# Double-buffering the first group of layer-1 operand tiles in the DLRM interaction kernel, with a semaphore for the second copy

A Trainium2 kernel in raw Bass, reviewed for correctness before it was run.

## The reference

~~~python
import numpy as np
import jax
import jax.numpy as jnp
def _softmax(x, axis=-1):
    return jax.nn.softmax(x, axis=axis)
def _gelu(x):
    return jax.nn.gelu(x, approximate=True)
def _silu(x):
    return jax.nn.silu(x)
def _sigmoid(x):
    return jax.nn.sigmoid(x)
def _layernorm(x, axis=-1, eps=1e-05):
    m = jnp.mean(x, axis=axis, keepdims=True)
    v = jnp.var(x, axis=axis, keepdims=True)
    return (x - m) / jnp.sqrt(v + eps)
def _scatter_add(tgt, idx, src, axis=0):
    return tgt.at[idx].add(src)
def _segment_sum(src, seg, n):
    return jax.ops.segment_sum(src, seg, n)
kernel_name = 'mk_dlrm_tower_d1_rec_r8_845043'
def setup_inputs(seed: int=0):
    np.random.seed(seed)
    _w = jnp.asarray
    def _rec_inputs():
        import jax
        import jax.numpy as jnp
        _tk = jax.random.key(seed)
        dense_ctx = jax.random.normal(jax.random.fold_in(_tk, 190), (512, 16), jnp.float32)
        ids = jnp.stack([jax.random.randint(jax.random.fold_in(_tk, 200 + f), (512,), 0, v, jnp.int32) for f, v in enumerate([1000, 1000, 1250, 1000, 1000, 125000, 125000, 1000, 1000, 125000, 12500, 125000, 1250, 1000, 12500, 1000, 1250, 125000, 12500, 125000, 1000, 1000, 1000, 1000, 1000, 1000, 1000, 125000, 1000, 12500, 1250, 1000, 125000, 1000, 1250, 125000, 12500, 1250, 1250])], axis=1)
        tbl_0 = 0.05 * jax.random.normal(jax.random.fold_in(_tk, 500 + 0), (1000, 16), jnp.float32)
        tbl_1 = 0.05 * jax.random.normal(jax.random.fold_in(_tk, 500 + 1), (1000, 16), jnp.float32)
        tbl_2 = 0.05 * jax.random.normal(jax.random.fold_in(_tk, 500 + 2), (1250, 16), jnp.float32)
        tbl_3 = 0.05 * jax.random.normal(jax.random.fold_in(_tk, 500 + 3), (1000, 16), jnp.float32)
        tbl_4 = 0.05 * jax.random.normal(jax.random.fold_in(_tk, 500 + 4), (1000, 16), jnp.float32)
        tbl_5 = 0.05 * jax.random.normal(jax.random.fold_in(_tk, 500 + 5), (125000, 16), jnp.float32)
        tbl_6 = 0.05 * jax.random.normal(jax.random.fold_in(_tk, 500 + 6), (125000, 16), jnp.float32)
        tbl_7 = 0.05 * jax.random.normal(jax.random.fold_in(_tk, 500 + 7), (1000, 16), jnp.float32)
        tbl_8 = 0.05 * jax.random.normal(jax.random.fold_in(_tk, 500 + 8), (1000, 16), jnp.float32)
        tbl_9 = 0.05 * jax.random.normal(jax.random.fold_in(_tk, 500 + 9), (125000, 16), jnp.float32)
        tbl_10 = 0.05 * jax.random.normal(jax.random.fold_in(_tk, 500 + 10), (12500, 16), jnp.float32)
        tbl_11 = 0.05 * jax.random.normal(jax.random.fold_in(_tk, 500 + 11), (125000, 16), jnp.float32)
        tbl_12 = 0.05 * jax.random.normal(jax.random.fold_in(_tk, 500 + 12), (1250, 16), jnp.float32)
        tbl_13 = 0.05 * jax.random.normal(jax.random.fold_in(_tk, 500 + 13), (1000, 16), jnp.float32)
        tbl_14 = 0.05 * jax.random.normal(jax.random.fold_in(_tk, 500 + 14), (12500, 16), jnp.float32)
        tbl_15 = 0.05 * jax.random.normal(jax.random.fold_in(_tk, 500 + 15), (1000, 16), jnp.float32)
        tbl_16 = 0.05 * jax.random.normal(jax.random.fold_in(_tk, 500 + 16), (1250, 16), jnp.float32)
        tbl_17 = 0.05 * jax.random.normal(jax.random.fold_in(_tk, 500 + 17), (125000, 16), jnp.float32)
        tbl_18 = 0.05 * jax.random.normal(jax.random.fold_in(_tk, 500 + 18), (12500, 16), jnp.float32)
        tbl_19 = 0.05 * jax.random.normal(jax.random.fold_in(_tk, 500 + 19), (125000, 16), jnp.float32)
        tbl_20 = 0.05 * jax.random.normal(jax.random.fold_in(_tk, 500 + 20), (1000, 16), jnp.float32)
        tbl_21 = 0.05 * jax.random.normal(jax.random.fold_in(_tk, 500 + 21), (1000, 16), jnp.float32)
        tbl_22 = 0.05 * jax.random.normal(jax.random.fold_in(_tk, 500 + 22), (1000, 16), jnp.float32)
        tbl_23 = 0.05 * jax.random.normal(jax.random.fold_in(_tk, 500 + 23), (1000, 16), jnp.float32)
        tbl_24 = 0.05 * jax.random.normal(jax.random.fold_in(_tk, 500 + 24), (1000, 16), jnp.float32)
        tbl_25 = 0.05 * jax.random.normal(jax.random.fold_in(_tk, 500 + 25), (1000, 16), jnp.float32)
        tbl_26 = 0.05 * jax.random.normal(jax.random.fold_in(_tk, 500 + 26), (1000, 16), jnp.float32)
        tbl_27 = 0.05 * jax.random.normal(jax.random.fold_in(_tk, 500 + 27), (125000, 16), jnp.float32)
        tbl_28 = 0.05 * jax.random.normal(jax.random.fold_in(_tk, 500 + 28), (1000, 16), jnp.float32)
        tbl_29 = 0.05 * jax.random.normal(jax.random.fold_in(_tk, 500 + 29), (12500, 16), jnp.float32)
        tbl_30 = 0.05 * jax.random.normal(jax.random.fold_in(_tk, 500 + 30), (1250, 16), jnp.float32)
        tbl_31 = 0.05 * jax.random.normal(jax.random.fold_in(_tk, 500 + 31), (1000, 16), jnp.float32)
        tbl_32 = 0.05 * jax.random.normal(jax.random.fold_in(_tk, 500 + 32), (125000, 16), jnp.float32)
        tbl_33 = 0.05 * jax.random.normal(jax.random.fold_in(_tk, 500 + 33), (1000, 16), jnp.float32)
        tbl_34 = 0.05 * jax.random.normal(jax.random.fold_in(_tk, 500 + 34), (1250, 16), jnp.float32)
        tbl_35 = 0.05 * jax.random.normal(jax.random.fold_in(_tk, 500 + 35), (125000, 16), jnp.float32)
        tbl_36 = 0.05 * jax.random.normal(jax.random.fold_in(_tk, 500 + 36), (12500, 16), jnp.float32)
        tbl_37 = 0.05 * jax.random.normal(jax.random.fold_in(_tk, 500 + 37), (1250, 16), jnp.float32)
        tbl_38 = 0.05 * jax.random.normal(jax.random.fold_in(_tk, 500 + 38), (1250, 16), jnp.float32)
        _rk = jax.random.fold_in(_tk, 7)
        W_top1 = 0.0693375 * jax.random.normal(jax.random.fold_in(_tk, 801), (208, 512), jnp.float32)
        W_top2 = 0.0441942 * jax.random.normal(jax.random.fold_in(_tk, 802), (512, 256), jnp.float32)
        W_top3 = 0.0625 * jax.random.normal(jax.random.fold_in(_tk, 803), (256, 1), jnp.float32)
        b_top1 = jnp.zeros((512,), jnp.float32)
        b_top2 = jnp.zeros((256,), jnp.float32)
        return (dense_ctx, ids, tbl_0, tbl_1, tbl_2, tbl_3, tbl_4, tbl_5, tbl_6, tbl_7, tbl_8, tbl_9, tbl_10, tbl_11, tbl_12, tbl_13, tbl_14, tbl_15, tbl_16, tbl_17, tbl_18, tbl_19, tbl_20, tbl_21, tbl_22, tbl_23, tbl_24, tbl_25, tbl_26, tbl_27, tbl_28, tbl_29, tbl_30, tbl_31, tbl_32, tbl_33, tbl_34, tbl_35, tbl_36, tbl_37, tbl_38, W_top1, b_top1, W_top2, b_top2, W_top3)
    dense_ctx, ids, tbl_0, tbl_1, tbl_2, tbl_3, tbl_4, tbl_5, tbl_6, tbl_7, tbl_8, tbl_9, tbl_10, tbl_11, tbl_12, tbl_13, tbl_14, tbl_15, tbl_16, tbl_17, tbl_18, tbl_19, tbl_20, tbl_21, tbl_22, tbl_23, tbl_24, tbl_25, tbl_26, tbl_27, tbl_28, tbl_29, tbl_30, tbl_31, tbl_32, tbl_33, tbl_34, tbl_35, tbl_36, tbl_37, tbl_38, W_top1, b_top1, W_top2, b_top2, W_top3 = _rec_inputs()
    def _L0_rec_setup():
        import jax, jax.numpy as jnp
        import numpy as np
        key = jax.random.key(seed)
        k1, k2, k3 = jax.random.split(key, 3)
        B, F0, D = (1024, 39, 16)
        L = 128
        hash_x = jax.random.normal(k1, (B, F0, D), dtype=jnp.float32)
        W0 = jax.random.normal(k2, (F0 * F0, L), dtype=jnp.float32) * 0.05
        W1 = jax.random.normal(k3, (F0 * (L // 2), L), dtype=jnp.float32) * 0.05
        return {'hash_x': hash_x, 'W0': W0, 'W1': W1}
    _L0_rec_all = _L0_rec_setup()
    _L0_rec_in = {k: v for k, v in _L0_rec_all.items() if k in ('W0', 'W1')}
    del _L0_rec_all
    return {'dense_ctx': dense_ctx, 'ids': ids, 'tbl_0': tbl_0, 'tbl_1': tbl_1, 'tbl_2': tbl_2, 'tbl_3': tbl_3, 'tbl_4': tbl_4, 'tbl_5': tbl_5, 'tbl_6': tbl_6, 'tbl_7': tbl_7, 'tbl_8': tbl_8, 'tbl_9': tbl_9, 'tbl_10': tbl_10, 'tbl_11': tbl_11, 'tbl_12': tbl_12, 'tbl_13': tbl_13, 'tbl_14': tbl_14, 'tbl_15': tbl_15, 'tbl_16': tbl_16, 'tbl_17': tbl_17, 'tbl_18': tbl_18, 'tbl_19': tbl_19, 'tbl_20': tbl_20, 'tbl_21': tbl_21, 'tbl_22': tbl_22, 'tbl_23': tbl_23, 'tbl_24': tbl_24, 'tbl_25': tbl_25, 'tbl_26': tbl_26, 'tbl_27': tbl_27, 'tbl_28': tbl_28, 'tbl_29': tbl_29, 'tbl_30': tbl_30, 'tbl_31': tbl_31, 'tbl_32': tbl_32, 'tbl_33': tbl_33, 'tbl_34': tbl_34, 'tbl_35': tbl_35, 'tbl_36': tbl_36, 'tbl_37': tbl_37, 'tbl_38': tbl_38, 'W_top1': W_top1, 'b_top1': b_top1, 'W_top2': W_top2, 'b_top2': b_top2, 'W_top3': W_top3, 'L0_rec_W0': _L0_rec_in['W0'], 'L0_rec_W1': _L0_rec_in['W1']}
def reference(dense_ctx, ids, tbl_0, tbl_1, tbl_2, tbl_3, tbl_4, tbl_5, tbl_6, tbl_7, tbl_8, tbl_9, tbl_10, tbl_11, tbl_12, tbl_13, tbl_14, tbl_15, tbl_16, tbl_17, tbl_18, tbl_19, tbl_20, tbl_21, tbl_22, tbl_23, tbl_24, tbl_25, tbl_26, tbl_27, tbl_28, tbl_29, tbl_30, tbl_31, tbl_32, tbl_33, tbl_34, tbl_35, tbl_36, tbl_37, tbl_38, W_top1, b_top1, W_top2, b_top2, W_top3, L0_rec_W0, L0_rec_W1):
    import jax
    import jax.numpy as jnp
    def _L0_rec_ref(hash_x, W0, W1):
        import jax, jax.numpy as jnp
        import numpy as np
        x0 = hash_x
        B, F0, D = x0.shape
        L = W0.shape[1]
        z0 = jnp.einsum('bid,bjd->bdij', x0, x0).reshape(B, D, F0 * F0)
        cur0 = jax.nn.relu(jnp.einsum('bdk,kl->bld', z0, W0))
        next_h, direct0 = jnp.split(cur0, 2, axis=1)
        Fk = next_h.shape[1]
        z1 = jnp.einsum('bid,bjd->bdij', x0, next_h).reshape(B, D, F0 * Fk)
        cur1 = jax.nn.relu(jnp.einsum('bdk,kl->bld', z1, W1))
        result = jnp.concatenate([direct0, cur1], axis=1)
        return jnp.sum(result, axis=-1)
    e = jnp.stack([tbl_0[ids[:, 0]], tbl_1[ids[:, 1]], tbl_2[ids[:, 2]], tbl_3[ids[:, 3]], tbl_4[ids[:, 4]], tbl_5[ids[:, 5]], tbl_6[ids[:, 6]], tbl_7[ids[:, 7]], tbl_8[ids[:, 8]], tbl_9[ids[:, 9]], tbl_10[ids[:, 10]], tbl_11[ids[:, 11]], tbl_12[ids[:, 12]], tbl_13[ids[:, 13]], tbl_14[ids[:, 14]], tbl_15[ids[:, 15]], tbl_16[ids[:, 16]], tbl_17[ids[:, 17]], tbl_18[ids[:, 18]], tbl_19[ids[:, 19]], tbl_20[ids[:, 20]], tbl_21[ids[:, 21]], tbl_22[ids[:, 22]], tbl_23[ids[:, 23]], tbl_24[ids[:, 24]], tbl_25[ids[:, 25]], tbl_26[ids[:, 26]], tbl_27[ids[:, 27]], tbl_28[ids[:, 28]], tbl_29[ids[:, 29]], tbl_30[ids[:, 30]], tbl_31[ids[:, 31]], tbl_32[ids[:, 32]], tbl_33[ids[:, 33]], tbl_34[ids[:, 34]], tbl_35[ids[:, 35]], tbl_36[ids[:, 36]], tbl_37[ids[:, 37]], tbl_38[ids[:, 38]]], axis=1)
    z = _L0_rec_ref(e, L0_rec_W0, L0_rec_W1)
    z = z.reshape(z.shape[0], -1)
    h = jnp.concatenate([z, dense_ctx], axis=1)
    h = jnp.maximum(h @ W_top1 + b_top1, 0.0)
    h = jnp.maximum(h @ W_top2 + b_top2, 0.0)
    y = h @ W_top3
    return y
_drawn_inputs = setup_inputs
def setup_inputs(seed=0):
    import zlib
    import numpy as np
    out = dict(_drawn_inputs(seed))
    spreads = {'b_top1': (0.0, 0.8), 'b_top2': (0.0, 0.453)}
    factors = {'tbl_0': 8.0,
     'tbl_1': 8.0,
     'tbl_2': 8.0,
     'tbl_3': 8.0,
     'tbl_4': 8.0,
     'tbl_5': 8.0,
     'tbl_6': 8.0,
     'tbl_7': 8.0,
     'tbl_8': 8.0,
     'tbl_9': 8.0,
     'tbl_10': 8.0,
     'tbl_11': 8.0,
     'tbl_12': 8.0,
     'tbl_13': 8.0,
     'tbl_14': 8.0,
     'tbl_15': 8.0,
     'tbl_16': 8.0,
     'tbl_17': 8.0,
     'tbl_18': 8.0,
     'tbl_19': 8.0,
     'tbl_20': 8.0,
     'tbl_21': 8.0,
     'tbl_22': 8.0,
     'tbl_23': 8.0,
     'tbl_24': 8.0,
     'tbl_25': 8.0,
     'tbl_26': 8.0,
     'tbl_27': 8.0,
     'tbl_28': 8.0,
     'tbl_29': 8.0,
     'tbl_30': 8.0,
     'tbl_31': 8.0,
     'tbl_32': 8.0,
     'tbl_33': 8.0,
     'tbl_34': 8.0,
     'tbl_35': 8.0,
     'tbl_36': 8.0,
     'tbl_37': 8.0,
     'tbl_38': 8.0,
     'L0_rec_W1': 8.0}
    for name, (base, spread) in spreads.items():
        noise = np.random.default_rng([zlib.crc32(name.encode()), seed]).standard_normal(out[name].shape)
        drawn = base * np.exp(spread * noise) if base else spread * noise
        out[name] = jnp.asarray(drawn.astype(out[name].dtype))
    for name, factor in factors.items():
        out[name] = (out[name] * factor).astype(out[name].dtype)
    return out
~~~

## The kernel before

This version passed the check below.

~~~python
from contextlib import ExitStack
import numpy as np
import concourse.bass as bass
from concourse import mybir
ALU = mybir.AluOpType
ACT = mybir.ActivationFunctionType
F32 = mybir.dt.float32
BF16 = mybir.dt.bfloat16
I32 = mybir.dt.int32
AX_X = mybir.AxisListType.X
P = 128
F = 39
D = 16
B = 512
NF1 = 64
L = 128
PARTS = 3
XR = PARTS * F
BT = B // P
DC = 4
NC = DC * P
Q = D // DC
CH = BT * Q
SHIFTS = F // 2 + 1
T0 = -(-SHIFTS // 3)
T1 = -(-F // 2)
K0 = [F * min(3, SHIFTS - 3 * g) for g in range(T0)]
K1 = [NF1 * min(2, F - 2 * t) for t in range(T1)]
RING = 4
GROUP = 4
AHEAD = RING - 1
PER = T0 + T1
ITEMS = 1 + PER
GROUPS = T1 // GROUP
H1, H2 = 512, 256
M1, M2 = H1 // P, H2 // P
DENSE = 16
T_AT = 10
CUR1_SUM_AT, DIRECT_SUM_AT = 3, T0 + 3
H1_AT, H2_AT, Y_AT, H1_DIRECT_AT = 12, 17, 22, 25
UNROLL = Q
LOOPS = (CH - 2) // UNROLL
PART_COLS = [(0, B - P), (B - P, B)]
FIRST_FIELDS = 32
assert ITEMS % RING == 0 and (1 + T0) % RING == 0 and T1 % GROUP == 0
def spread_matrix():
    cols = [[p % F for p in range(XR)]]
    cols += [[(p % F + 3 * g + p // F) % F for p in range(K0[g])] for g in range(T0)]
    m = np.zeros((XR, 1 + T0, P), np.float32)
    for c, picks in enumerate(cols):
        for p, i in enumerate(picks):
            m[i::F, c, p] = 1.0
    return m
def tower(nc, ids, dense_t, tables, spread_c, ident_c, w0a, w0b, w1, wt1, b1, wt2, b2, wt3, out):
    with ExitStack() as ctx:
        def sb(name, shape, dt=F32):
            return ctx.enter_context(nc.sbuf_tensor(name, shape, dt))
        def bank(name):
            return ctx.enter_context(nc.psum_tensor(name, [P, NC], F32))
        def sem(name):
            return ctx.enter_context(nc.semaphore(name))
        ids_sb = sb("ids_sb", [P, BT * F], I32)
        spread = sb("spread", [XR, 1 + T0, P], BF16)
        ident = sb("ident", [P, P], BF16)
        w0_ij = sb("w0_ij", [XR, T0, L])
        w0_ji = sb("w0_ji", [XR, T0, L])
        w0_sum = sb("w0_sum", [XR, T0, L])
        w1_sb = sb("w1_sb", [P, T1, L])
        wt1_a = sb("wt1_a", [P, H1])
        wt1_b = sb("wt1_b", [P, H1])
        wt2_sb = sb("wt2_sb", [P, M1, H2])
        wt3_sb = sb("wt3_sb", [P, M2])
        b1_sb = sb("b1_sb", [P, M1])
        b2_sb = sb("b2_sb", [P, M2])
        e = sb("e", [P, BT, F * D])
        rest = sb("rest", [P, D, F])
        x_rows = nc.dram_tensor("x_rows", [2, F + 1, NC], F32, kind="Internal").ap()
        parts = sb("parts", [P, BT * D, PARTS, F], BF16)
        xp = sb("xp", [XR, Q, NC], BF16)
        x3 = sb("x3", [XR, NC])
        opnd1 = sb("opnd1", [P, T1, NC])
        hh = sb("hh", [P, 2, NC])
        prod = sb("prod", [P, RING, NC])
        direct = sb("direct", [P, NC])
        cur1 = sb("cur1", [P, NC])
        direct_q = sb("direct_q", [P, CH, P])
        cur1_q = sb("cur1_q", [P, CH, P])
        zin_a = sb("zin_a", [P, B])
        zin_b = sb("zin_b", [P, B])
        cur1_pre = sb("cur1_pre", [P, P])
        h1_sb = sb("h1_sb", [P, M1, B])
        h2_sb = sb("h2_sb", [P, M2, B])
        y_sb = sb("y_sb", [1, B])
        ring = [bank(f"ring{r}") for r in range(RING)]
        acc0 = bank("acc0")
        acc1 = bank("acc1")
        xt_ps = bank("xt_ps")
        h2_ps = [xt_ps, bank("h2_ps")]
        ids_in = sem("ids_in")
        spread_in = sem("spread_in")
        ident_in = sem("ident_in")
        w0_in = sem("w0_in")
        w1_in = sem("w1_in")
        mlp_in = sem("mlp_in")
        gathered = [sem(f"gathered{t}") for t in range(BT)]
        gathered_first = sem("gathered_first")
        split_step = sem("split_step")
        split_first = sem("split_first")
        split_done = sem("split_done")
        x_stored = sem("x_stored")
        opnd1_in = [sem(f"opnd1_in{g}") for g in range(GROUPS)]
        zeroed = sem("zeroed")
        w0_ready = sem("w0_ready")
        transposed = sem("transposed")
        xp_ready = sem("xp_ready")
        x3_spread = sem("x3_spread")
        x3_ready = sem("x3_ready")
        spread_done = sem("spread_done")
        prod_ready = sem("prod_ready")
        contracted = sem("contracted")
        h_ready = sem("h_ready")
        cur1_ready = sem("cur1_ready")
        direct_summed = sem("direct_summed")
        cur1_summed = sem("cur1_summed")
        cur1_pre_ready = sem("cur1_pre_ready")
        zin_a_ready = sem("zin_a_ready")
        zin_b_ready = sem("zin_b_ready")
        h1_mm = sem("h1_mm")
        h1_ready = sem("h1_ready")
        h2_mm = sem("h2_mm")
        h2_ready = sem("h2_ready")
        y_mm = sem("y_mm")
        y_ready = sem("y_ready")
        stored = sem("stored")
        block = ctx.enter_context(nc.Block())
        FIRST, LAST = (0, -1), (0, CH - 1)
        def chunk(c, more=0):
            return c[0] * UNROLL + (c[1] + more)
        def at(c, where):
            return isinstance(c[0], int) and c == where
        def made(c, k):
            if at(c, FIRST):
                return k
            return c[0] * (UNROLL * PER) + (T0 + c[1] * PER + k - (T0 if at(c, LAST) else 0))
        def spread_before(c, k):
            return k if at(c, FIRST) else c[0] * (UNROLL * T0) + (T0 + c[1] * T0 + k)
        def products(c):
            return range(T0) if at(c, FIRST) else range(T0, PER) if at(c, LAST) else range(PER)
        def items(c):
            return ([] if at(c, LAST) else [0]) + [k + 1 for k in products(c)]
        def split(ops, engine, t, f0, f1, done, before):
            x = e[:, t, f0 * D:f1 * D].rearrange("p (i d) -> p d i", d=D)
            high, middle, low = (parts[:, t * D:(t + 1) * D, k, f0:f1] for k in range(PARTS))
            left = rest[:, :, f0:f1]
            ops.tensor_copy(high, x).then_inc(done, 1)
            engine.wait_ge(done, before + 1)
            ops.tensor_tensor(left, x, high, ALU.subtract).then_inc(done, 1)
            engine.wait_ge(done, before + 2)
            ops.tensor_copy(middle, left).then_inc(done, 1)
            engine.wait_ge(done, before + 3)
            return ops.tensor_tensor(low, left, middle, ALU.subtract)
        def run_steps(engine, step):
            step((0, 0), (0, 1))
            with engine.Fori(0, LOOPS) as i:
                for r in range(1, 1 + UNROLL):
                    step((i, r), (i, r + 1))
            for c in range(1 + LOOPS * UNROLL, CH):
                step((0, c), (0, c + 1) if c + 1 < CH else None)
        def known_after(c, n):
            return not isinstance(c[0], int) or c[1] + n < CH
        @block.sync
        def _(sp):
            sp.dma_start(ids_sb[:, :], ids).then_inc(ids_in, 16)
            sp.dma_start(ident[:, :], ident_c).then_inc(ident_in, 16)
            sp.dma_start(spread[:, :, :], spread_c).then_inc(spread_in, 16)
            def spread_by_dma(c):
                def early(value):
                    return value if isinstance(value, int) else sp.snap(value)
                here = x_rows[(c[1] + 1) % 2]
                stored_after = early(16 * chunk(c, 2))
                used = early(made(c, T0 + GROUP))
                sp.wait_ge(x3_ready, chunk(c, 2))
                sp.dma_start(here[0:F, :], x3[0:F, :]).then_inc(x_stored, 16)
                sp.wait_ge(x_stored, stored_after)
                for g in range(GROUPS):
                    if not at(c, FIRST):
                        sp.wait_ge(prod_ready, used if g == 0 else made(c, T0 + GROUP * (g + 1)))
                    for half in range(2):
                        tiles = slice(g * GROUP, min((g + 1) * GROUP, (F - half + 1) // 2))
                        rows = here.rearrange("(t h) n -> h t n", h=2)[half, tiles, :]
                        sp.dma_start(opnd1[half * NF1:(half + 1) * NF1, tiles, :],
                                     rows.partition_broadcast(NF1)).then_inc(opnd1_in[g], 16)
            def step(c, following):
                if known_after(c, 1):
                    spread_by_dma(c)
            spread_by_dma(FIRST)
            run_steps(sp, step)
            sp.wait_ge(y_ready, len(PART_COLS))
            sp.dma_start(out, y_sb[:, :]).then_inc(stored, 16)
            sp.wait_ge(stored, 16)
        MLP_IN = 8 * 16
        @block.gpsimd
        def _(pool):
            def gather(t):
                for f in range(F):
                    pool.indirect_dma_start(
                        out=e[:, t, f * D:(f + 1) * D], out_offset=None, in_=tables[f],
                        in_offset=bass.IndirectOffsetOnAxis(
                            ap=ids_sb[:, t * F + f:t * F + f + 1], axis=0),
                    ).then_inc(gathered_first if t == 0 and f < FIRST_FIELDS else gathered[t], 16)
            pool.wait_ge(ids_in, 16)
            gather(0)
            for t in range(1, BT):
                gather(t)
                pool.wait_ge(gathered[t], 16 * F)
                pool.wait_ge(split_done, t)
                split(nc.gpsimd, pool, t, 0, F, split_step, 3 * (t - 1)).then_inc(split_done, 1)
        @block.tensor
        def _(pe):
            def transpose(c, more):
                n = chunk(c, more)
                pe.wait_ge(split_done, c[0] + ((c[1] + more) // Q + 1))
                if not at(c, FIRST) or more != 1:
                    pe.wait_ge(xp_ready, n)
                for j in range(DC):
                    lhs = parts[:, bass.ds(n * DC + j, 1), :, :].rearrange("p a k i -> p (a k i)")
                    last = nc.tensor.matmul(xt_ps[0:XR, j * P:(j + 1) * P], lhs, ident[:, :],
                                            start=True, stop=True)
                last.then_inc(transposed, 1)
            def spread_x(c, item):
                if item > T0:
                    return
                if item == 0:
                    pe.wait_ge(xp_ready, chunk(c, 2))
                if item == RING:
                    pe.wait_ge(x3_ready, chunk(c, 2))
                m = XR if item == 0 else K0[item - 1]
                nc.tensor.matmul(ring[item % RING][0:m, :], spread[:, item, 0:m],
                                 xp[:, (c[1] + 1) % Q, :],
                                 start=True, stop=True).then_inc(x3_spread if item == 0 else spread_done, 1)
            def contract(c, k):
                if k == 0 and not at(c, FIRST):
                    pe.wait_ge(h_ready, chunk(c, 1))
                if k == T0 and not at(c, (0, 0)):
                    pe.wait_ge(cur1_ready, chunk(c))
                pe.wait_ge(prod_ready, made(c, k + 1))
                z = prod[:, (k + 1) % RING, :]
                if k < T0:
                    ins = nc.tensor.matmul(acc0[:, :], w0_sum[0:K0[k], k, :], z[0:K0[k], :],
                                           start=(k == 0), stop=(k == T0 - 1))
                else:
                    t = k - T0
                    ins = nc.tensor.matmul(acc1[:, :], w1_sb[0:K1[t], t, :], z[0:K1[t], :],
                                           start=(t == 0), stop=(t == T1 - 1))
                ins.then_inc(contracted, 1)
            def mlp_h1(part, half):
                lo, hi = PART_COLS[part]
                pe.wait_ge(zin_b_ready if half else zin_a_ready, part + 1)
                for m in range(M1):
                    cols = slice(m * P, (m + 1) * P)
                    w, z = ((wt1_a, zin_a), (wt1_b, zin_b))[half]
                    ins = nc.tensor.matmul(ring[m][:, lo:hi], w[:, cols], z[:, lo:hi],
                                           start=(half == 0), stop=(half == 1))
                    if half:
                        ins.then_inc(h1_mm, 1)
            def mlp_h2(part):
                lo, hi = PART_COLS[part]
                for k in range(M1):
                    pe.wait_ge(h1_ready, part * M1 + k + 1)
                    for m in range(M2):
                        ins = nc.tensor.matmul(h2_ps[m][:, lo:hi], wt2_sb[:, k, m * P:(m + 1) * P],
                                               h1_sb[:, k, lo:hi], start=(k == 0), stop=(k == M1 - 1))
                        if k == M1 - 1:
                            ins.then_inc(h2_mm, 1)
            def mlp_y(part):
                lo, hi = PART_COLS[part]
                for m in range(M2):
                    pe.wait_ge(h2_ready, part * M2 + m + 1)
                    ins = nc.tensor.matmul(acc0[0:1, lo:hi], wt3_sb[:, m:m + 1], h2_sb[:, m, lo:hi],
                                           start=(m == 0), stop=(m == M2 - 1))
                ins.then_inc(y_mm, 1)
            def step(c, following):
                now = [(c, m) for m in items(c)]
                stream = now + ([(following, m) for m in items(following)[:AHEAD]] if following else [])
                for place, (_, item) in enumerate(now):
                    if place + AHEAD < len(stream):
                        spread_x(*stream[place + AHEAD])
                    if item > 0:
                        contract(c, item - 1)
                    if item == T_AT and known_after(c, 2):
                        transpose(c, 2)
                    if at(c, LAST):
                        if item == H1_AT:
                            pe.wait_ge(mlp_in, MLP_IN)
                            pe.wait_ge(h_ready, CH)
                            mlp_h1(0, 0)
                            mlp_h1(0, 1)
                        if item == H2_AT:
                            mlp_h2(0)
                        if item == Y_AT:
                            mlp_y(0)
                        if item == H1_DIRECT_AT:
                            pe.wait_ge(h1_ready, M1)
                            mlp_h1(1, 0)
            pe.wait_ge(ident_in, 16)
            transpose(FIRST, 1)
            pe.wait_ge(spread_in, 16)
            for m in items(FIRST)[:AHEAD]:
                spread_x(FIRST, m)
            transpose(FIRST, 2)
            pe.wait_ge(w0_ready, 1)
            pe.wait_ge(w1_in, 32)
            step(FIRST, (0, 0))
            run_steps(pe, step)
            mlp_h1(1, 1)
            mlp_h2(1)
            mlp_y(1)
        @block.scalar
        def _(act):
            act.dma_start(w0_ij[:, :, :], w0a).then_inc(w0_in, 16)
            act.dma_start(w0_ji[:, :, :], w0b).then_inc(w0_in, 16)
            whole = F * NF1 // P
            act.dma_start(w1_sb[:, 0:whole, :],
                         w1[0:whole * P, :].rearrange("(t p) l -> p t l", p=P)).then_inc(w1_in, 16)
            act.dma_start(w1_sb[0:K1[-1], whole, :], w1[whole * P:, :]).then_inc(w1_in, 16)
            act.wait_ge(zeroed, 2)
            act.dma_start(wt1_a[0:DENSE, :], wt1[NF1 + L:, :]).then_inc(mlp_in, 16)
            act.dma_start(wt1_a[NF1:P, :], wt1[0:NF1, :]).then_inc(mlp_in, 16)
            act.dma_start(wt1_b[:, :], wt1[NF1:NF1 + L, :]).then_inc(mlp_in, 16)
            act.dma_start(zin_a[0:DENSE, :], dense_t).then_inc(mlp_in, 16)
            act.dma_start(wt2_sb[:, :, :], wt2.rearrange("(m p) n -> p m n", p=P)).then_inc(mlp_in, 16)
            act.dma_start(wt3_sb[:, :], wt3).then_inc(mlp_in, 16)
            act.dma_start(b1_sb[:, :], b1).then_inc(mlp_in, 16)
            act.dma_start(b2_sb[:, :], b2).then_inc(mlp_in, 16)
            def take_xp(c, more):
                act.wait_ge(transposed, chunk(c, more + 1))
                nc.scalar.activation(xp[:, (c[1] + more) % Q, :], xt_ps[0:XR, :],
                                     ACT.Copy).then_inc(xp_ready, 1)
            def take_x3(c, more):
                if not (at(c, FIRST) and more == 1):
                    act.wait_ge(x_stored, 16 * chunk(c, more))
                act.wait_ge(x3_spread, chunk(c, more + 1))
                nc.scalar.activation(x3[:, :], ring[0][0:XR, :], ACT.Copy).then_inc(x3_ready, 1)
            def take_h(c):
                act.wait_ge(contracted, made(c, T0))
                h = hh[:, (c[1] + 1) % 2, :]
                nc.scalar.activation(h[0:NF1, :], acc0[0:NF1, :], ACT.Relu)
                nc.scalar.activation(h[NF1:P, :], acc0[0:NF1, :], ACT.Relu)
                nc.scalar.activation(direct[NF1:P, :], acc0[NF1:P, :], ACT.Relu).then_inc(h_ready, 1)
            def mlp(part):
                lo, hi = PART_COLS[part]
                act.wait_ge(mlp_in, MLP_IN)
                for m in range(M1):
                    act.wait_ge(h1_mm, part * M1 + m + 1)
                    nc.scalar.activation(h1_sb[:, m, lo:hi], ring[m][:, lo:hi], ACT.Relu,
                                         bias=b1_sb[:, m:m + 1]).then_inc(h1_ready, 1)
                for m in range(M2):
                    act.wait_ge(h2_mm, part * M2 + m + 1)
                    nc.scalar.activation(h2_sb[:, m, lo:hi], h2_ps[m][:, lo:hi], ACT.Relu,
                                         bias=b2_sb[:, m:m + 1]).then_inc(h2_ready, 1)
                act.wait_ge(y_mm, part + 1)
                nc.scalar.activation(y_sb[:, lo:hi], acc0[0:1, lo:hi], ACT.Copy).then_inc(y_ready, 1)
            def step(c, following):
                if at(c, LAST):
                    mlp(0)
                if known_after(c, 1):
                    take_h(c)
                if known_after(c, 2):
                    take_xp(c, 2)
                    take_x3(c, 2)
                act.wait_ge(contracted, made(c, PER))
                nc.scalar.activation(cur1[:, :], acc1[:, :], ACT.Relu).then_inc(cur1_ready, 1)
            take_xp(FIRST, 1)
            take_x3(FIRST, 1)
            take_xp(FIRST, 2)
            take_h(FIRST)
            take_x3(FIRST, 2)
            run_steps(act, step)
            mlp(1)
        @block.vector
        def _(dve):
            def product(c, k):
                if k == 0:
                    dve.wait_ge(x3_ready, chunk(c, 2))
                if k == T0:
                    dve.wait_ge(h_ready, chunk(c, 1))
                if k < T0:
                    dve.wait_ge(spread_done, spread_before(c, k + 1))
                elif (k - T0) % GROUP == 0:
                    dve.wait_ge(opnd1_in[(k - T0) // GROUP], 32 * chunk(c, 1))
                since = RING - 1 if 0 < k + 1 < RING else RING
                if not (isinstance(c[0], int) and made(c, k) < since):
                    dve.wait_ge(contracted, made(c, k + 1 - since))
                item = k + 1
                m = (K0 + K1)[k]
                x = ring[item % RING] if k < T0 else opnd1[:, k - T0, :]
                other = x3 if k < T0 else hh[:, c[1] % 2, :]
                nc.vector.tensor_tensor(prod[0:m, item % RING, :], x[0:m, :],
                                        other[0:m, :], ALU.mult).then_inc(prod_ready, 1)
            def sum_direct(c):
                dve.wait_ge(h_ready, chunk(c, 2))
                n = chunk(c, 1)
                nc.vector.tensor_reduce(direct_q[NF1:P, bass.ds(n, 1), :].rearrange("p a b -> p (a b)"),
                                        direct[NF1:P, :].rearrange("p (d b) -> p b d", d=DC),
                                        AX_X, ALU.add).then_inc(direct_summed, 1)
            def sum_cur1(c, more):
                dve.wait_ge(cur1_ready, chunk(c, more + 1))
                n = chunk(c, more)
                nc.vector.tensor_reduce(cur1_q[:, bass.ds(n, 1), :].rearrange("p a b -> p (a b)"),
                                        cur1[:, :].rearrange("p (d b) -> p b d", d=DC),
                                        AX_X, ALU.add).then_inc(cur1_summed, 1)
            def zin(to, sums, p0, t0, t1, summed):
                dve.wait_ge(summed, Q * t1)
                dve.wait_ge(mlp_in, MLP_IN)
                return nc.vector.tensor_reduce(
                    to[p0:P, t0 * P:t1 * P].rearrange("p (t b) -> p t b", b=P),
                    sums[p0:P, t0 * Q:t1 * Q, :].rearrange("p (t q) b -> p t b q", q=Q),
                    AX_X, ALU.add)
            def step(c, following):
                for k in products(c):
                    product(c, k)
                    if at(c, FIRST):
                        continue
                    if k == (CUR1_SUM_AT if not at(c, LAST) else T0) and not at(c, (0, 0)):
                        sum_cur1(c, -1)
                    if k == DIRECT_SUM_AT and not at(c, LAST):
                        sum_direct(c)
                    if at(c, (0, CH - 3)) and k == PER - 1:
                        zin(zin_a, direct_q, NF1, 0, BT - 1, direct_summed).then_inc(zin_a_ready, 1)
                    if at(c, (0, CH - 2)) and k == PER - 1:
                        zin(zin_b, cur1_q, 0, 0, BT - 1, cur1_summed).then_inc(zin_b_ready, 1)
                    if at(c, LAST) and k == T0 + 2:
                        zin(zin_a, direct_q, NF1, BT - 1, BT, direct_summed).then_inc(zin_a_ready, 1)
                    if at(c, LAST) and k == T0 + 4:
                        dve.wait_ge(cur1_summed, CH - 1)
                        nc.vector.tensor_reduce(
                            cur1_pre[:, :], cur1_q[:, CH - Q:CH - 1, :].rearrange("p q b -> p b q"),
                            AX_X, ALU.add).then_inc(cur1_pre_ready, 1)
            nc.vector.memset(wt1_a[:, :], 0.0).then_inc(zeroed, 1)
            nc.vector.memset(zin_a[:, :], 0.0).then_inc(zeroed, 1)
            dve.wait_ge(w0_in, 32)
            nc.vector.tensor_tensor(w0_sum[:, :, :], w0_ij[:, :, :], w0_ji[:, :, :],
                                    ALU.add).then_inc(w0_ready, 1)
            dve.wait_ge(gathered_first, 16 * FIRST_FIELDS)
            split(nc.vector, dve, 0, 0, FIRST_FIELDS, split_first, 0)
            dve.wait_ge(gathered[0], 16 * (F - FIRST_FIELDS))
            split(nc.vector, dve, 0, FIRST_FIELDS, F, split_first, 3).then_inc(split_done, 1)
            step(FIRST, None)
            sum_direct(FIRST)
            run_steps(dve, step)
            sum_cur1(LAST, 0)
            dve.wait_ge(cur1_summed, CH)
            dve.wait_ge(cur1_pre_ready, 1)
            nc.vector.tensor_tensor(zin_b[:, B - P:B], cur1_pre[:, :], cur1_q[:, CH - 1, :],
                                    ALU.add).then_inc(zin_b_ready, 1)
def layer0_rows():
    ij = np.full((XR, T0), -1)
    ji = np.full((XR, T0), -1)
    for g in range(T0):
        for p in range(K0[g]):
            i, s = p % F, 3 * g + p // F
            j = (i + s) % F
            ij[p, g] = i * F + j
            ji[p, g] = j * F + i if s else -1
    return ij, ji
def kernel(**inputs):
    import ml_dtypes
    import concourse.bacc as bacc
    from concourse.bass_utils import run_bass_kernel_spmd
    a = {k: np.ascontiguousarray(v) for k, v in inputs.items()}
    w0 = np.concatenate([a["L0_rec_W0"], np.zeros((1, L), np.float32)])
    ij, ji = layer0_rows()
    arrays = {
        "ids": np.ascontiguousarray(a["ids"].reshape(BT, P, F).transpose(1, 0, 2)).reshape(P, BT * F),
        "dense_t": np.ascontiguousarray(a["dense_ctx"].T),
        **{f"tbl_{f}": a[f"tbl_{f}"] for f in range(F)},
        "spread_c": spread_matrix().astype(ml_dtypes.bfloat16),
        "ident_c": np.eye(P, dtype=ml_dtypes.bfloat16),
        "w0a": w0[ij],
        "w0b": w0[ji],
        "w1": a["L0_rec_W1"],
        "wt1": a["W_top1"],
        "b1": np.ascontiguousarray(a["b_top1"].reshape(M1, P).T),
        "wt2": a["W_top2"],
        "b2": np.ascontiguousarray(a["b_top2"].reshape(M2, P).T),
        "wt3": np.ascontiguousarray(a["W_top3"].reshape(M2, P).T),
    }
    nc = bacc.Bacc("TRN2", target_bir_lowering=False, num_devices=1)
    t = {k: nc.dram_tensor(k, v.shape, mybir.dt.from_np(v.dtype), kind="ExternalInput").ap()
         for k, v in arrays.items()}
    out = nc.dram_tensor("y", (1, B), F32, kind="ExternalOutput").ap()
    tower(nc, t["ids"], t["dense_t"], [t[f"tbl_{f}"] for f in range(F)], t["spread_c"], t["ident_c"],
          t["w0a"], t["w0b"], t["w1"], t["wt1"], t["b1"], t["wt2"], t["b2"], t["wt3"], out)
    r = run_bass_kernel_spmd(nc, [arrays], core_ids=[0])
    return r.results[0]["y"].reshape(B, 1)
~~~

## The change

The layer-1 operand tiles `opnd1` are broadcast from DRAM in five groups of four. The first group of the next chunk had to wait until the vector engine had consumed the same group of the current chunk. The change gives group 0 a second home in four extra tiles, chosen by chunk parity, with its own semaphore. The sync engine can then load group 0 as soon as that chunk's rows are stored in DRAM. The early register snapshots, one of which served the removed wait, go with it.

~~~diff
--- before.py
+++ after.py
@@ -77,9 +77,9 @@
         x_rows = nc.dram_tensor("x_rows", [2, F + 1, NC], F32, kind="Internal").ap()
         parts = sb("parts", [P, BT * D, PARTS, F], BF16)
         xp = sb("xp", [XR, Q, NC], BF16)
         x3 = sb("x3", [XR, NC])
-        opnd1 = sb("opnd1", [P, T1, NC])
+        opnd1 = sb("opnd1", [P, T1 + GROUP, NC])
         hh = sb("hh", [P, 2, NC])
         prod = sb("prod", [P, RING, NC])
         direct = sb("direct", [P, NC])
         cur1 = sb("cur1", [P, NC])
@@ -107,9 +107,9 @@
         split_step = sem("split_step")
         split_first = sem("split_first")
         split_done = sem("split_done")
         x_stored = sem("x_stored")
-        opnd1_in = [sem(f"opnd1_in{g}") for g in range(GROUPS)]
+        opnd1_in = [sem(f"opnd1_in{g}") for g in range(GROUPS + 1)]
         zeroed = sem("zeroed")
         w0_ready = sem("w0_ready")
         transposed = sem("transposed")
         xp_ready = sem("xp_ready")
@@ -143,8 +143,10 @@
                 return k
             return c[0] * (UNROLL * PER) + (T0 + c[1] * PER + k - (T0 if at(c, LAST) else 0))
         def spread_before(c, k):
             return k if at(c, FIRST) else c[0] * (UNROLL * T0) + (T0 + c[1] * T0 + k)
+        def place1(parity, t):
+            return T1 + t if t < GROUP and parity % 2 else t
         def products(c):
             return range(T0) if at(c, FIRST) else range(T0, PER) if at(c, LAST) else range(PER)
         def items(c):
             return ([] if at(c, LAST) else [0]) + [k + 1 for k in products(c)]
@@ -173,24 +175,22 @@
             sp.dma_start(ids_sb[:, :], ids).then_inc(ids_in, 16)
             sp.dma_start(ident[:, :], ident_c).then_inc(ident_in, 16)
             sp.dma_start(spread[:, :, :], spread_c).then_inc(spread_in, 16)
             def spread_by_dma(c):
-                def early(value):
-                    return value if isinstance(value, int) else sp.snap(value)
                 here = x_rows[(c[1] + 1) % 2]
-                stored_after = early(16 * chunk(c, 2))
-                used = early(made(c, T0 + GROUP))
                 sp.wait_ge(x3_ready, chunk(c, 2))
                 sp.dma_start(here[0:F, :], x3[0:F, :]).then_inc(x_stored, 16)
-                sp.wait_ge(x_stored, stored_after)
+                sp.wait_ge(x_stored, 16 * chunk(c, 2))
                 for g in range(GROUPS):
-                    if not at(c, FIRST):
-                        sp.wait_ge(prod_ready, used if g == 0 else made(c, T0 + GROUP * (g + 1)))
+                    if g > 0 and not at(c, FIRST):
+                        sp.wait_ge(prod_ready, made(c, T0 + GROUP * (g + 1)))
                     for half in range(2):
                         tiles = slice(g * GROUP, min((g + 1) * GROUP, (F - half + 1) // 2))
                         rows = here.rearrange("(t h) n -> h t n", h=2)[half, tiles, :]
-                        sp.dma_start(opnd1[half * NF1:(half + 1) * NF1, tiles, :],
-                                     rows.partition_broadcast(NF1)).then_inc(opnd1_in[g], 16)
+                        places = [place1(c[1] + 1, t) for t in (tiles.start, tiles.stop - 1)]
+                        sp.dma_start(opnd1[half * NF1:(half + 1) * NF1, places[0]:places[1] + 1, :],
+                                     rows.partition_broadcast(NF1)
+                                     ).then_inc(opnd1_in[places[0] // GROUP], 16)
             def step(c, following):
                 if known_after(c, 1):
                     spread_by_dma(c)
             spread_by_dma(FIRST)
@@ -386,15 +386,19 @@
                     dve.wait_ge(h_ready, chunk(c, 1))
                 if k < T0:
                     dve.wait_ge(spread_done, spread_before(c, k + 1))
                 elif (k - T0) % GROUP == 0:
-                    dve.wait_ge(opnd1_in[(k - T0) // GROUP], 32 * chunk(c, 1))
+                    group = place1(c[1], k - T0) // GROUP
+                    if k == T0:
+                        dve.wait_ge(opnd1_in[group], 32 * (c[0] * (UNROLL // 2) + (c[1] // 2 + 1)))
+                    else:
+                        dve.wait_ge(opnd1_in[group], 32 * chunk(c, 1))
                 since = RING - 1 if 0 < k + 1 < RING else RING
                 if not (isinstance(c[0], int) and made(c, k) < since):
                     dve.wait_ge(contracted, made(c, k + 1 - since))
                 item = k + 1
                 m = (K0 + K1)[k]
-                x = ring[item % RING] if k < T0 else opnd1[:, k - T0, :]
+                x = ring[item % RING] if k < T0 else opnd1[:, place1(c[1], k - T0), :]
                 other = x3 if k < T0 else hh[:, c[1] % 2, :]
                 nc.vector.tensor_tensor(prod[0:m, item % RING, :], x[0:m, :],
                                         other[0:m, :], ALU.mult).then_inc(prod_ready, 1)
             def sum_direct(c):
~~~

## The check

The check is the build for the chip, then a run in the instruction-level simulator with its race detector on. The run must end, and the outputs must be finite and agree with the reference within bounds. The ways it can end:

A. it passes
B. a data race: two accesses to the same memory (SBUF, PSUM or DRAM) that nothing orders, a PSUM bank conflict among them
C. a semaphore race: a wait that different increments can meet, or an increment or clear that is not ordered with a wait and can change what the wait sees
D. deadlock or hang: instructions wait on each other for ever, whether the build finds the cycle, the simulator stops, or the run times out
E. NaN or inf turns up in an output or on the way
F. wrong values: finite, but they differ from the reference by more than the check allows
G. a read of memory that was never written or still holds another tile's data, or an access out of bounds
H. the build refuses the kernel: no space, an operand or instruction that the hardware rules do not allow, or a check of the builder such as low-precision accumulation
I. the chip stops the program with an error

## The review, before the run

Sizes: T0=7, T1=20, PER=27, GROUPS=5, CH=16, UNROLL=4, LOOPS=3. Steps run FIRST=-1, then 0, then 1..12 in the loop, then 13, 14, 15. In step c, `spread_by_dma(c)` loads chunk c+1, and the vector engine consumes chunk c for k>=7.

**Reuse of group 0 slots (highest risk: a wait was removed).** Chunk c+1 writes the slots that chunk c-1 read in step c-1 at k=7..10. Two chains order this.
- On SP, the preceding `spread_by_dma(c-1)` ended with g=4 waiting on `made(c, T0 + GROUP * (g + 1))`. For that step this is `made(c-1, 27)`, every product of step c-1.
- Independently, `x3_ready >= c+2` needs the `x3_spread` matmul of step c. PE issues it at place 25 of step c-1, after `contract(c-1, 23)` has waited for 24 products.

FIRST takes no product waits, but c=FIRST and c=0 write slots 0..3 and 20..23 for the first time. Chunk 2 is the first reuse, and it follows SP's full wait in c=0.

**Groups 1 to 4.** These are still single-buffered and keep their waits: `if g > 0 and not at(c, FIRST)`. For g=1 the value covers k=7..14, so tiles 4..7 are consumed. Dropping the g=0 wait weakens nothing later, because the g=1 wait is stronger.

**Semaphore counts.** Two halves add 32 per chunk. Group 0 of even chunks goes to `opnd1_in[0]`. For odd chunks `places[0] // GROUP` = 20//4 = 5, which is in range of `GROUPS + 1` = 6 semaphores.

The vector wait is `32 * (c[0] * (UNROLL // 2) + (c[1] // 2 + 1))`, that is 32*(n//2+1) for chunk n=4i+r:
- n=0 and n=1 wait for 32, and n=2 for 64.
- r=4, i=0 (n=4) waits for 96, and even chunks 0, 2, 4 give 96.
- n=13 waits for 224, and there are seven odd chunks up to 13.
- n=15 waits for 256, with eight odd chunks.

Groups 1..4 still rise by 32 every chunk, matching `32 * chunk(c, 1)`.

**Shared increments.** Chunk c+1's group 0 can now land before the vector engine waits for chunk c's. The two use different semaphores, so neither can satisfy the other's wait. The next pair on the same semaphore is issued only after the vector engine has passed its wait for chunk c-1. Both halves are needed to reach each threshold.

**Parity inside the loop.** UNROLL is 4, so chunk parity equals `c[1] % 2` in the loop and in the peeled steps. SP uses `c[1] + 1` and the vector engine uses `c[1]`, so both name the same chunk. FIRST gives parity 0 on SP and never reaches `place1` on the vector engine.

**DRAM rows.** The loads follow `sp.wait_ge(x_stored, 16 * chunk(c, 2))`, the same value as before without the snapshot. `x_rows[(c+1)%2]` is overwritten only after chunk c-1's loads arrived, since k=23 waited for group 4. Row 39 is still never read: half 1 stops at tile 18, and the last product uses 64 partitions.

**x3.** The store still precedes ACT's next overwrite through its `x_stored` wait. The products that read `x3` finish before `take_h` passes.

**Shapes and space.** For odd chunks the destination is `opnd1[.., 20:24, :]`, four tiles against a four-tile source. The last group gives 16:20 and 16:19. `opnd1` grows from 40 to 48 KiB per partition, and all SBUF tensors sum to about 163 KiB, under the 208 KiB usable figure. About 44 semaphores are declared out of the 256 on the core, of which some are reserved.

**Deadlock.** The change removes a wait and adds none; each new threshold is reached exactly. Step 14 loads chunk 15 and step 15 loads nothing.

**Numerics.** The same values are multiplied in the same order.

**Least trusted place:** the parity-specific wait value at `k == T0`, because it must follow the split semaphore through loop and peeled steps. The counts above agree for every trip.

Chances: A 94%, B 2%, C 1%, D 1%, E 0.3%, F 0.7%, G 0.3%, H 0.5%, I 0.2%.

Forecast: A

## The result

The version passed the check.

## An earlier try

An earlier version of this change failed with a semaphore race:

~~~text
SemaphoreRace: SP (I-71) increments semaphore 115:opnd1_in0 from 32 to 48 and is not ordered after DVE (I-1997)'s wait for it >= 32, which can be met by SP (I-58) (incremented it to 16), SP (I-59) (incremented it to 32) and also by SP (I-59) (incremented it to 32) and this update: on hardware the wait may pass after either.
~~~

From that version to this one:

~~~diff
--- before.py
+++ after.py
@@ -108,7 +108,7 @@
         split_first = sem("split_first")
         split_done = sem("split_done")
         x_stored = sem("x_stored")
-        opnd1_in = [sem(f"opnd1_in{g}") for g in range(GROUPS)]
+        opnd1_in = [sem(f"opnd1_in{g}") for g in range(GROUPS + 1)]
         zeroed = sem("zeroed")
         w0_ready = sem("w0_ready")
         transposed = sem("transposed")
@@ -188,7 +188,8 @@
                         rows = here.rearrange("(t h) n -> h t n", h=2)[half, tiles, :]
                         places = [place1(c[1] + 1, t) for t in (tiles.start, tiles.stop - 1)]
                         sp.dma_start(opnd1[half * NF1:(half + 1) * NF1, places[0]:places[1] + 1, :],
-                                     rows.partition_broadcast(NF1)).then_inc(opnd1_in[g], 16)
+                                     rows.partition_broadcast(NF1)
+                                     ).then_inc(opnd1_in[places[0] // GROUP], 16)
             def step(c, following):
                 if known_after(c, 1):
                     spread_by_dma(c)
@@ -386,7 +387,11 @@
                 if k < T0:
                     dve.wait_ge(spread_done, spread_before(c, k + 1))
                 elif (k - T0) % GROUP == 0:
-                    dve.wait_ge(opnd1_in[(k - T0) // GROUP], 32 * chunk(c, 1))
+                    group = place1(c[1], k - T0) // GROUP
+                    if k == T0:
+                        dve.wait_ge(opnd1_in[group], 32 * (c[0] * (UNROLL // 2) + (c[1] // 2 + 1)))
+                    else:
+                        dve.wait_ge(opnd1_in[group], 32 * chunk(c, 1))
                 since = RING - 1 if 0 < k + 1 < RING else RING
                 if not (isinstance(c[0], int) and made(c, k) < since):
                     dve.wait_ge(contracted, made(c, k + 1 - since))
~~~

## Which parts matter

Each of these was run through the same check:

- the change without its part at lines 177 to 187 (from `def early(value):`) of the kernel before: passed the check
- the change without its part at lines 191 to 192 (from `sp.dma_start(opnd1[half * NF1:(half + 1) * NF1, tiles, :],`) of the kernel before: failed with a data race ("RaceCondition: Single-core race (core 0) / WRITE(opnd1) without proper synchronization with prior op READ(opnd1) which is DVE instruction #27, but this WRITE is only synchronized with DVE instructions through #18. The current op is SDMA packets on HWDGE queue of SP (qSPDynamicHW) engines 0,1,2,3,4,5,6,7,8,9,10,11,12,13,14,15 (#15 on engine 0). / Prior Instruction I-1998 : DVE TensorTensor wait:S[contracted]>=11 out=[dt.float32@prod_set:[[2048, 128], [1, 512]]] in=[dt.float32@opnd1_set:[[12288, 128], [1, 512]], dt.float32@hh_set:[[1024, 128], [1, 512]]] o")
- the change without its part at lines 390 to 396 (from `dve.wait_ge(opnd1_in[(k - T0) // GROUP], 32 * chunk(c, 1))`) of the kernel before: deadlocked ("DeadlockException: Deadlock detected! / simulate(): machine quiescent with 10 timeline(s) still parked — deadlock: /   core 0 I-1079: parked on DeviceAcquire { device: Engine { engine: PE, component: WAIT_STAGE }, role: OTHER, parts: DeviceParts { mask: 65535, mode: 0 } }")

## Why

Chunk n's group 0 is loaded by `spread_by_dma` in step n-1 and read by the vector engine in step n at k=7..10. With the old g=0 wait gone, chunk n+1's group 0 can be issued before step n has read chunk n's. Three things must then follow chunk parity together: the slots written, the semaphore raised, and the vector engine's wait and read.

**Slots.** `return T1 + t if t < GROUP and parity % 2 else t` sends odd chunks to tiles 20..23 and even chunks to 0..3. The run without lines 191 to 192 wrote tiles 0..3 for every chunk, and it raced.
- Its reader waits for `contracted` >= 11. For step 0 at k=7 the code gives `made(c, k + 1 - since)` = 7 + 4 = 11.
- The vector instructions count out to the same place. There are 2 memsets, 1 add for `w0_sum`, 8 in the two splits and 7 products of FIRST, which makes 18. `sum_direct(FIRST)` is 19, products k=0..6 of step 0 are 20 to 26, and k=7 is 27.
- The message says the write was synchronized only through #18, while the read is #27. So chunk 1's load ran onto chunk 0's tiles with nothing ordering it after step 0's reads.

With two homes, tiles 0..3 are next written by chunk 2, in step 1's `spread_by_dma`. Before that, step 0's call waited at g=4 for `made(c, T0 + GROUP * (g + 1))` = 34 products from the start of the run, which takes in all of step 0. The same holds two chunks apart everywhere.

**Semaphore.** The earlier try already had the two homes but raised `opnd1_in[0]` for every chunk. The update from 32 to 48 is the third on that semaphore, so it is the first half of chunk 1, since each chunk adds two increments of 16. The wait for >= 32 is chunk 0's. Nothing ordered that update after the wait, so chunk 1's increments could stand in for one of chunk 0's halves. The Trainium skill's page "DMA: Bandwidth & Descriptors" describes the same hazard and asks for one semaphore per in-flight slot. `.then_inc(opnd1_in[places[0] // GROUP], 16)` sends group 0 of odd chunks to index 5. The next increment on either semaphore is now two chunks later, behind the g=4 wait and so behind the vector engine's wait.

**Wait value.** Each of the two semaphores gains 32 every second chunk, so chunk n must wait for 32*(n//2+1). `32 * (c[0] * (UNROLL // 2) + (c[1] // 2 + 1))` gives that, because UNROLL is even.

The run without lines 390 to 396 kept `32 * chunk(c, 1)` on index 0, and it deadlocked. By count, steps 0 and 1 can pass: 32 comes from chunk 0 and 64 from chunk 2. In step 2 the vector engine waits at k=7 for 96. The increment that reaches 96 is chunk 4's, which SP issues in step 3's call. Earlier in its code, in step 2's call, SP waits at g=1 for products through k=14 of step 2. The vector engine is still before k=7, so each waits for the other. The message names a parked PE instruction; the trip is derived from the code.

**The removed wait.** Leaving out lines 177 to 187 keeps the old g=0 wait and the snapshots, and that version passed. Correctness therefore does not depend on their removal.

**Not settled.** How much time the earlier load saves is not shown. Which of the two orderings for slot reuse, the g=4 wait or the `x3_ready` chain, would suffice alone was not run.

## On a chip

The pass does not show that the earlier group 0 load shortens the kernel on a chip; nothing shown bears on that. The two halves of a group share one semaphore while both are in flight. The wait asks for both full counts, by the DMA page's rule that only the full count means the data has landed. That holds here because the next pair on the same semaphore is issued after the vector engine has passed this wait; the earlier try also asked for both counts and lacked that order.

## The review in hindsight

The forecast was right. The deciding step was "The two use different semaphores, so neither can satisfy the other's wait", followed by the remark that the next pair on the same semaphore is issued only after the vector engine's wait has passed. The earlier try failed on exactly that point. The run without lines 191 to 192 likewise confirms the separate slots.

"Least trusted place" named the parity-specific wait value, and the run that left out that value, together with its semaphore index and the read, deadlocked, so the doubt was well placed.

The deadlock paragraph is right but short. It rests on "The change removes a wait and adds none; each new threshold is reached exactly", with the counts above it taken through chunk n's own load. A count alone does not show that an increment can be issued before its waiter needs it. The line left unsaid is that chunk n's group 0 load, issued in step n-1's `spread_by_dma`, sits behind no wait for a product of step n. `if g > 0 and not at(c, FIRST)` and the earlier call's g=4 wait, on step n-2's products, show it.

## What to carry to other kernels

When a buffer gets a second copy so that a load can start sooner, and the next load's increments could meet the current wait, split its completion semaphore too. The earlier try had separate memory and still failed, because the next load's increments could meet the current wait; the Trainium skill's DMA page asks for one semaphore per in-flight slot. Then recompute every wait for the slower count of each semaphore, and change writer and reader together: leaving out the load's part gave a data race, and leaving out the wait and read gave a deadlock. Check also that each increment can be issued before its waiter blocks the issuer, and that the next load into the same copy, with its increments, is still ordered after that copy's last wait and read.
